# A change to a kernel

A Trainium2 kernel in Tile. Each change is traced through the code before it is run; then its result is given, and at the end why.

## The inputs

From the reference program:

~~~python
kernel_name = 'mk_prb_d2_jaxref_r4_730af6'
~~~

The reference program's inputs, by name, type and shape:

~~~text
L0_attn_x: float32 [1, 4096, 256]
L0_attn_W_q: float32 [256, 256]
L0_attn_W_k: float32 [256, 256]
L0_attn_W_v: float32 [256, 256]
L0_attn_W_g: float32 [256, 256]
L0_attn_W_o: float32 [256, 256]
L0_attn_log_decay: float32 [256]
L0_ffn_expert_sel: float32 [16, 256]
L0_ffn_keys: float32 [16, 256, 128]
L0_ffn_values: float32 [16, 128, 256]
L1_attn_Wg: float32 [4, 256, 256]
L1_attn_bg: float32 [4, 256]
L1_attn_Wv: float32 [4, 256, 256]
L1_attn_bv: float32 [4, 256]
L1_attn_Wd: float32 [4, 256, 256]
L1_attn_bd: float32 [4, 256]
L1_attn_gate_W: float32 [256, 4]
L1_ffn_gate_w: float32 [8, 256]
L1_ffn_gate_b: float32 [8]
L1_ffn_expert_bias: float32 [8]
L1_ffn_w1: float32 [8, 256, 1024]
L1_ffn_b1: float32 [8, 1024]
L1_ffn_w2: float32 [8, 1024, 256]
L1_ffn_b2: float32 [8, 256]
~~~

## The kernel

This version passes the check below. Parts that the changes do not touch are left out, as marked.

~~~python
from contextlib import ExitStack
from itertools import cycle, repeat
import numpy as np
import concourse.bass as bass
import concourse.tile as tile
from concourse import mybir
from concourse._compat import with_exitstack
from concourse.masks import make_identity, make_upper_triangular
F32 = mybir.dt.float32
I32 = mybir.dt.int32
AF = mybir.ActivationFunctionType
ALU = mybir.AluOpType
AX = mybir.AxisListType
P = 128
T, D = 4096, 256
DC = D // P
CHUNK = 32
TB = 512
NB = T // TB
HB = TB // 2
NT = TB // P
NTT = T // P
E0, H0 = 16, 128
EG = 4
SG = 2
QC = 32
SEVEN = 7
M = 4
E1, FF = 8, 1024
FC = FF // P
SL = 256
SN = SL // P
NF = (T - E1 * P) // SL
NU = (T + E1 * (P - 1)) // P - NF * SN
MU = T // P - NF * SN
NS = NF + NU
NC = T // SL
NG = M + E1
EPS = 1e-5
RG = T + P
PADS = E1 * RG
PE, SP, ACT, DVE, POOL = (getattr(mybir.EngineType, k) for k in ("PE", "SP", "Activation", "DVE", "Pool"))
@with_exitstack
def tile_two_layers(
    ctx: ExitStack,
    tc: tile.TileContext,
    x: bass.AP,
    w_qkgvo: bass.AP,
    log_decay: bass.AP,
    e_sel: bass.AP,
    e_keys: bass.AP,
# ... lines 52 to 59 left out
    w2: bass.AP,
    b2: bass.AP,
    out: bass.AP,
):
    nc = tc.nc
    const = ctx.enter_context(tc.tile_pool(name="const", bufs=1, side="left"))
    dram = ctx.enter_context(tc.tile_pool(name="dram", bufs=1, space=bass.MemoryType.DRAM))
    res = ctx.enter_context(tc.tile_pool(name="res", bufs=1, side="left"))
    small = ctx.enter_context(tc.tile_pool(name="small", bufs=2, side="left"))
    ident = const.tile([P, P], F32, name="ident")
    make_identity(nc, ident)
    before = const.tile([P, P], F32, name="before")
    make_upper_triangular(nc, before, val=1.0, diag=False)
    ones = const.tile([P, P], F32, name="ones")
    nc.gpsimd.memset(ones, 1.0)
    xs = {}
    def load_x(b):
        xs[b] = res.tile([P, NT, D], F32, name=f"x_{b}", tag="x", bufs=5)
        nc.sync.dma_start(out=xs[b], in_=x[b * TB : (b + 1) * TB, :].rearrange("(n p) d -> p n d", p=P))
    load_x(0)
    dec = const.tile([P, 1], F32, name="dec")
    nc.sync.dma_start(out=dec, in_=log_decay[0:1, 0:1].broadcast_to([P, 1]))
    nc.scalar.activation(dec, dec, AF.Sigmoid)
    step = const.tile([P, P], F32, name="step")
    nc.vector.tensor_scalar(step, ones, dec, None, ALU.mult)
    nc.vector.memset(step.rearrange("p (g c) -> p g c", c=CHUNK)[:, :, 0:1], 0.0)
    mask = const.tile([P, P], F32, name="mask")
    nc.vector.tensor_tensor_scan(mask, step, ident, 0.0, ALU.mult, ALU.add)
    last = res.tile([P, M, DC], F32, name="last")
    iota = const.tile([P, NC], I32, name="iota")
    nc.gpsimd.iota(iota, pattern=[[1, NC]], base=0, channel_multiplier=0)
    count = const.tile([P, NC], F32, name="count")
    nc.vector.tensor_copy(count, iota)
    rank = const.tile([P, E1], F32, name="rank")
    nc.vector.tensor_scalar(rank, count[:, :E1], -1.0, float(E1), ALU.mult, ALU.add)
    ids = const.tile([P, NTT], I32, name="ids")
    nc.gpsimd.iota(ids, pattern=[[P, NTT]], base=0, channel_multiplier=1)
    region = const.tile([P, E1], F32, name="region")
    nc.vector.tensor_scalar(region, count[:, :E1], float(RG), None, ALU.mult)
    run = const.tile([P, E1], F32, name="run")
    nc.vector.tensor_copy(run, region)
    keep = const.tile([P, E1, NT], F32, name="keep")
    nc.vector.memset(keep, 1.0)
    nc.vector.memset(keep[:, :, 0:1], 0.0)
    pad = const.tile([P, D + 1], F32, name="pad")
    nc.gpsimd.memset(pad, 0.0)
    nc.gpsimd.memset(pad[:, D : D + 1].bitcast(I32), T)
    sel_d = [dram.tile([E0, TB], F32, name=f"sel_d_{b}") for b in range(NB)]
    comb_d = [dram.tile([M, TB], F32, name=f"comb_d_{b}") for b in range(NB)]
    xs_d = dram.tile([PADS + SL, D + 1], F32, name="xs_d")
    base_d = dram.tile([T + 1, D], F32, name="base_d")
    def inverse_root(y, var):
        v = small.tile([P, NT], F32, name="v_eps")
        nc.vector.tensor_scalar(v, var, EPS, None, ALU.add)
        bits = small.tile([P, NT], I32, name="bits")
        nc.vector.tensor_scalar(bits, v.bitcast(I32), 1, None, ALU.logical_shift_right)
        nc.vector.tensor_scalar(y.bitcast(I32), bits, -1.0, float(0x5F3759DF), ALU.mult, ALU.add)
        s = small.tile([P, NT], F32, name="newton")
        for _ in range(4):
            nc.vector.scalar_tensor_tensor(s, y, -0.5, y, ALU.mult, ALU.mult)
            nc.vector.tensor_mul(s, s, v)
            nc.vector.scalar_tensor_tensor(y, s, 1.5, y, ALU.add, ALU.mult)
    def layernorm(xt, xn, mv, rstd):
        st = small.tile([P, NT, nc.vector.BN_STATS_DIM], F32, name="st")
        for n in range(NT):
            nc.vector.bn_stats(st[:, n, :], xt[:, n, :])
            nc.vector.bn_aggr(mv[:, n, :], st[:, n, :])
            if n == NT // 2 - 1:
                yield
        inverse_root(rstd, mv[:, :, 1])
        yield
        for n in range(NT):
            nc.vector.tensor_scalar(
                xn[:, n, :D], xt[:, n, :], mv[:, n, 0:1], rstd[:, n : n + 1], ALU.subtract, ALU.mult
            )
    def transposed(ps, banks, dst, src):
        for c in range(DC):
            pt = ps.tile([P, TB], F32, name="pt", tag=next(banks))
            for n in range(NT):
                nc.tensor.transpose(pt[:, n * P : (n + 1) * P], src[:, n, c * P : (c + 1) * P], ident)
            nc.scalar.copy(dst[:, c, :], pt)
            yield
    def first_max(wk, lg, nt, k, name):
        top = wk.tile([P, nt], F32, name=f"top_{name}")
        nc.vector.tensor_reduce(top, lg, AX.X, ALU.max)
        oh = wk.tile([P, nt, k], F32, name=f"oh_{name}")
        nc.vector.tensor_tensor(oh, lg, top.unsqueeze(2).broadcast_to([P, nt, k]), ALU.is_equal)
        nc.vector.tensor_tensor(oh, oh, rank[:, E1 - k :].unsqueeze(1).broadcast_to([P, nt, k]), ALU.mult)
        lead = wk.tile([P, nt], F32, name=f"lead_{name}")
        nc.vector.tensor_reduce(lead, oh, AX.X, ALU.max)
        nc.vector.tensor_tensor(oh, oh, lead.unsqueeze(2).broadcast_to([P, nt, k]), ALU.is_equal)
        return top, oh
    bs = const.tile([P, 3, M, DC], F32, name="bs")
    scan_only = ctx.enter_context(ExitStack())
    sums_only = ctx.enter_context(ExitStack())
    psc1 = ctx.enter_context(tc.tile_pool(name="ps_scan", bufs=1, space=bass.MemoryType.PSUM))
    xn1T = {}
    def blocks(pool, src, name, tag, eng, bufs=2):
        w = pool.tile([P, SG, SEVEN, P], F32, name=name, tag=tag, bufs=bufs)
        for k in range(2):
            for q in range(SG):
                eng.dma_start(out=w[:, q, 2 * k : 2 * k + 2, :], in_=src[k][:, q])
        return w
    def weight_sums(w, eng):
        a11, a12, a21, a22, s4, s2, s3 = (w[:, :, k, :] for k in range(SEVEN))
        eng.tensor_sub(s3, a11, a21)
        eng.tensor_add(a21, a21, a22)
        eng.tensor_sub(s2, a21, a11)
        eng.tensor_sub(s4, a12, s2)
    def column_sums(pool, xT, name, bufs):
        t = pool.tile([P, 4, HB], F32, name=name, tag="sums", bufs=bufs)
        b11, b12, b21, b22 = (xT[:, c, h * HB : (h + 1) * HB] for c in range(DC) for h in range(2))
        nc.gpsimd.tensor_sub(t[:, 0, :], b12, b11)
        nc.gpsimd.tensor_sub(t[:, 1, :], b22, t[:, 0, :])
        nc.gpsimd.tensor_sub(t[:, 2, :], b22, b12)
        nc.gpsimd.tensor_sub(t[:, 3, :], b21, t[:, 1, :])
        return b11, b21, b22, t[:, 3, :], t[:, 0, :], t[:, 1, :], t[:, 2, :]
    def seven(name, w, cols, z, bank, keep):
        def product(k, to, start):
            at = (0, 1, 4, 3, 2, 5, 6)[k - 1]
            for q in range(SG):
                nc.tensor.matmul(
                    to[:, q, :], w[:, q, at, :], cols[k - 1], start=start and q == 0, stop=True,
                    skip_group_check=True,
                )
        px, py = bank(f"px_{name}"), bank(f"py_{name}")
        product(1, px, True)
        product(2, py, True)
        u1 = keep(f"u1_{name}")
        nc.scalar.copy(u1, px)
        nc.vector.tensor_add(z[0][:, :, :HB], py, u1)
        yield
        product(6, px, False)
        pv = bank(f"pv_{name}")
        product(7, pv, True)
        u2 = keep(f"u2_{name}")
        nc.scalar.copy(u2, px)
        yield
        product(5, px, False)
# ... lines 199 to 207 left out
    PAIRS = [p for m in range(0, M, 2) for p in (((2, m), (2, m + 1)), ((0, m), (1, m)), ((0, m + 1), (1, m + 1)))]
    CHUNKS = 4
    UNITS = len(PAIRS) * CHUNKS
    wsum_d = [dram.tile([P, SG, SEVEN, P], F32, name=f"wsum_d_{s}") for s in range(len(PAIRS))]
    wraw_d = [dram.tile([P, SG, 4, P], F32, name=f"wraw_d_{s}") for s in range(len(PAIRS))]
    scan_w, cols1, pieces = {}, {}, []
    FIRST_PLAIN = (NB - 2) * len(PAIRS) + len(PAIRS) // 2
    def pair(s):
        (i, m), (j, n) = PAIRS[s]
        w = w_scan[:, i : j + 1, m] if m == n else w_scan[:, i, m : n + 1]
        return [w[:, :, :, ec * P : (ec + 1) * P] for ec in range(DC)]
    def scan_weights(i):
        if i in scan_w or i >= NB * len(PAIRS):
            return
        s = i % len(PAIRS)
        if i >= FIRST_PLAIN:
            scan_w[i] = sk.tile([P, SG, 4, P], F32, name=f"wr_{i}", tag="wset", bufs=2)
            nc.sync.dma_start(out=scan_w[i], in_=wraw_d[s])
        else:
            scan_w[i] = sk.tile([P, SG, SEVEN, P], F32, name=f"ws_{i}", tag="wset", bufs=2)
            nc.sync.dma_start(out=scan_w[i], in_=wsum_d[s])
    def scan_sums():
        with tc.tile_pool(name="stage", bufs=1, side="left") as stage:
            w = {}
            for s in range(len(PAIRS) + 2):
                if s < len(PAIRS):
                    w[s] = blocks(stage, pair(s), f"wst_{s}", f"wst_{s}", nc.sync, 1)
                if 0 <= s - 1 < len(PAIRS):
                    nc.sync.dma_start(out=wraw_d[s - 1], in_=w[s - 1][:, :, :4, :])
                if s >= 2:
                    weight_sums(w[s - 2], nc.gpsimd)
                    nc.gpsimd.dma_start(out=wsum_d[s - 2], in_=w[s - 2])
                yield
    def activate(z, src, s, ec, lo, hi):
        for q, (i, m) in enumerate(PAIRS[s]):
            nc.scalar.activation(
                z[ec][:, q, lo:hi], src[:, q, :], AF.Tanh if i == 1 else AF.Sigmoid, bias=bs[:, i, m, ec : ec + 1]
            )
    banks = cycle(("px", "py", "pv"))
    def bank_of(i, name):
        return name if i % 2 or name == "pv" else {"px": "py", "py": "px"}[name]
    def plain(i, z, b, s):
        w = scan_w[i]
        for ec in range(DC):
            for q, (k, m) in enumerate(PAIRS[s]):
                p = psc1.tile([P, TB], F32, name=f"p_{i}_{ec}_{q}", tag=next(banks))
# ... lines 254 to 261 left out
    def scans(b):
        acc = sk.tile([P, DC, TB], F32, name=f"acc1_{b}", tag="acc1", bufs=2)
        sums[b] = acc
        decays = None
        def decay(z, ec):
            nc.vector.tensor_scalar(z[ec], z[ec], 0.998, 0.001, ALU.mult, ALU.add)
        def gate(z, ec, alone):
            (nc.gpsimd if alone else nc.vector).tensor_mul(z[ec][:, 1, :], z[ec][:, 0, :], z[ec][:, 1, :])
        def scan(z, a, m, ec):
            h = z[ec][:, 1, :]
            state = last[:, m, ec : ec + 1]
            nc.vector.tensor_tensor_scan(h, a[ec][:, m % 2, :], h, 0.0 if b == 0 else state, ALU.mult, ALU.add)
            if b + 1 < NB:
                nc.gpsimd.tensor_copy(state, h[:, TB - 1 : TB])
        def weigh(z, m, ec):
            w, h = z[ec][:, 0, :], z[ec][:, 1, :]
            if m == 0:
                nc.vector.tensor_mul(acc[:, ec, :], h, cb[m])
            else:
                nc.vector.tensor_mul(w, h, cb[m])
                nc.vector.tensor_add(acc[:, ec, :], acc[:, ec, :], w)
# ... lines 283 to 297 left out
        for s in range(len(PAIRS)):
# ... lines 299 to 302 left out
            z = [
                sk.tile([P, SG, TB], F32, name=f"z_{i}_{ec}", tag="za" if is_decay else "zg", bufs=4)
                for ec in range(DC)
            ]
            if is_decay:
                for _, m in PAIRS[s]:
                    cb[m] = sk.tile([P, TB], F32, name=f"cb_{b}_{m}", tag="cb", bufs=4)
                    nc.sync.dma_start(out=cb[m], in_=comb_d[b][m : m + 1, :].broadcast_to([P, TB]))
            if i >= FIRST_PLAIN:
                for _ in plain(i, z, b, s):
# ... lines 313 to 316 left out
            else:
                it = seven(
                    f"s{i}", scan_w[i], cols1[b], z,
                    lambda n, i=i: psc1.tile([P, SG, HB], F32, name=n, tag=bank_of(i, n[:2])),
                    lambda n: su.tile([P, SG, HB], F32, name=n, tag="u", bufs=4),
# ... lines 322 to 331 left out
                px = next(it)
                activate(z, px, s, 0, HB, TB)
                next(it)
                rest_of(it)
                if s + 1 == len(PAIRS):
                    cols1.pop(b)
                def end(z=z, s=s):
                    activate(z, z[1], s, 1, 0, TB)
                    follow(z, s)
                late.append(end)
# ... lines 342 to 346 left out
    def room(name):
        return psc1.tile([P, 2, D], F32, name=name, tag=bank_of(steps_done // CHUNKS, "py"))
    def scans_out(b):
        acc = sums.pop(b)
        for k in range(NT // 2):
            if k:
                yield
            pt = room(f"pt1_{b}_{k}")
            for i in range(2):
                for ec in range(DC):
                    n = 2 * k + i
                    nc.tensor.transpose(
                        pt[:, i, ec * P : (ec + 1) * P], acc[:, ec, n * P : (n + 1) * P], ident
                    )
            nc.vector.tensor_add(xs[b][:, 2 * k : 2 * k + 2, :], xs[b][:, 2 * k : 2 * k + 2, :], pt)
        nc.gpsimd.dma_start(out=base_d[b * TB : (b + 1) * TB, :].rearrange("(n p) d -> p n d", p=P), in_=xs[b])
        yield 0
    def all_scans():
        for b in range(NB):
            yield from scans(b)
    HALF = (1, 2, 2, 1, 1, 2, 2, 1)
    SCANS_AT = [(0,) * E0, (0,) * len(HALF) + HALF] + [HALF + HALF] * (NB - 2)
    scan_steps = all_scans()
    steps_done = 0
    def scan_step(k=1):
        nonlocal steps_done
        for _ in range(k):
            if finished and steps_done % CHUNKS == 2 and next(finished[0], 0) == 0:
                finished.pop(0)
            n = 2 if len(pieces) > 4 else 1
            due = pieces[:n]
            del pieces[:n]
            next(scan_steps)
            steps_done += 1
            for piece in due:
                piece()
    def rest_of(it):
        for _ in it:
            pass
    filled, written = [], []
    def apart(dma, others, reason):
        for other in others:
            tc.declare_no_dep(dma.ins, other.ins, reason=reason)
        others.append(dma)
    ctx.enter_context(tc.manual_schedule(engines={PE, SP, ACT, DVE}))
    with ExitStack() as l0:
        wp = l0.enter_context(tc.tile_pool(name="w0", bufs=1, side="right"))
        wk = l0.enter_context(tc.tile_pool(name="work0", bufs=1, side="right"))
        ps = l0.enter_context(tc.tile_pool(name="ps0", bufs=1, space=bass.MemoryType.PSUM))
        pacc = l0.enter_context(tc.tile_pool(name="pacc", bufs=2, space=bass.MemoryType.PSUM))
        third = cycle(("b", "c", "a"))
        spare = repeat("c")
        es = wp.tile([P, DC, QC], F32, name="es")
        nc.gpsimd.memset(es, 0.0)
        nc.sync.dma_start(out=es[:, :, :E0], in_=e_sel)
        def load_w(i, pool, **kw):
            w = pool.tile([P, DC, D], F32, name=f"w5_{i}", **kw)
            nc.sync.dma_start(out=w, in_=w_qkgvo[i])
            return w
        wq, wkk = (load_w(i, wk, tag="selb", bufs=3) for i in (0, 1))
        wg, wv, wo = (load_w(i, wp) for i in (2, 3, 4))
        load_x(1)
        keys, vals, ksum_d = {}, {}, []
        def key_sums(i):
            g = i % (E0 // EG)
            if i in keys or i >= NB * (E0 // EG):
                return
            if i < E0 // EG:
                group = e_keys[:, g * EG : (g + 1) * EG].rearrange("p (q i) c h -> p q i c h", i=2)
                keys[i] = blocks(wp, [group[:, :, k] for k in range(2)], f"keys_{i}", "keys", nc.sync)
                ksum_d.append(dram.tile([P, SG, SEVEN, H0], F32, name=f"ksum_d_{g}"))
                if i > 1:
                    first_sums(i)
            else:
                keys[i] = wp.tile([P, SG, SEVEN, H0], F32, name=f"keys_{i}", tag="keys", bufs=2)
                nc.sync.dma_start(out=keys[i], in_=ksum_d[g])
        def first_sums(i):
            weight_sums(keys[i], nc.gpsimd if i else nc.vector)
            nc.gpsimd.dma_start(out=ksum_d[i], in_=keys[i])
        def values(i):
            g = i % (E0 // EG)
            if i in vals or i >= NB * (E0 // EG):
                return
            vals[i] = wp.tile([P, EG, D], F32, name=f"vals_{i}", tag="vals", bufs=2)
            nc.sync.dma_start(out=vals[i], in_=e_vals[:, g * EG : (g + 1) * EG])
        for i in range(2):
            key_sums(i)
            values(i)
        gate_w_sb = const.tile([P, DC, QC], F32, name="gate_w_sb")
        nc.gpsimd.memset(gate_w_sb, 0.0)
        nc.sync.dma_start(out=gate_w_sb[:, :, :NG], in_=w_gate)
        gbias = const.tile([P, 2, E1], F32, name="gbias")
        nc.sync.dma_start(out=gbias[:, 0, :], in_=gate_b.broadcast_to([P, E1]))
        nc.sync.dma_start(out=gbias[:, 1, :], in_=expert_bias.broadcast_to([P, E1]))
        def load_late():
            nc.gpsimd.dma_start(out=bs, in_=b_scan)
            for n in range(SN):
                nc.gpsimd.dma_start(out=xs_d[PADS + n * P : PADS + (n + 1) * P, :], in_=pad)
            nc.gpsimd.dma_start(out=base_d[T : T + 1, :], in_=pad[0:1, :D])
        wqk = wp.tile([P, DC, D], F32, name="wqk")
        def fold():
            raw = []
            for j, w in enumerate((wq, wkk)):
                r = wk.tile([P, DC, D], F32, name=f"raw_{j}", tag=f"proj{j}")
                pt = ps.tile([P, DC, D], F32, name=f"ptw_{j}", tag=next(third))
                for ec in range(DC):
                    for c in range(DC):
                        nc.tensor.transpose(
                            pt[:, ec, c * P : (c + 1) * P], w[:, c, ec * P : (ec + 1) * P], ident
                        )
                nc.vector.tensor_copy(r, pt)
                raw.append(r)
            pw = ps.tile([P, DC, D], F32, name="pw", tag=next(third))
            for c in range(DC):
                for ec in range(DC):
                    nc.tensor.matmul(
                        pw[:, c, :], raw[0][:, ec, c * P : (c + 1) * P], raw[1][:, ec, :],
                        start=(ec == 0), stop=(ec == DC - 1),
                    )
            nc.vector.tensor_copy(wqk, pw)
        def quarters(to, w, xT):
            for c in range(DC):
                for n in range(NT):
                    nc.tensor.matmul(
                        to[n * QC : (n + 1) * QC, :], w[:, c, :], xT[:, c, n * P : (n + 1) * P],
                        start=(c == 0), stop=(c == DC - 1), tile_position=(0, n * QC),
                    )
        def norm0(b, out):
            xn = wk.tile([P, NT, D], F32, name=f"xn_{b}", tag="xn")
            mv = small.tile([P, NT, 2], F32, name="mv")
            rstd = small.tile([P, NT], F32, name="rstd")
            yield from layernorm(xs[b], xn, mv, rstd)
            yield
            xnT = wk.tile([P, DC, TB], F32, name=f"xnT_{b}", tag="xnT", bufs=2)
            yield from transposed(ps, third if b == 0 else spare, xnT, xn)
            for n in range(NT):
                nc.gpsimd.tensor_add(xs[b][:, n, :], xs[b][:, n, :], xn[:, n, :])
            psel = ps.tile([P, P], F32, name=f"psel_{b}", tag=next(third if b == 0 else spare))
            quarters(psel, es, xnT)
            sel = wk.tile([P, P], F32, name=f"sel_{b}", tag="sel", bufs=1)
            nc.scalar.activation(sel, psel, AF.Sigmoid)
            for n in range(NT):
                nc.sync.dma_start(out=sel_d[b][:, n * P : (n + 1) * P], in_=sel[n * QC : n * QC + E0, :])
            out[b] = xnT
            yield
        def attention0(b, xnT):
            proj = []
            banks = cycle(("b", "c", "a"))
            for i, w in enumerate((wqk, wg)):
                t = wk.tile([P, DC, TB], F32, name=f"proj{i}_{b}", tag=f"proj{i}")
                for ec in range(DC):
                    pp = ps.tile([P, TB], F32, name=f"pp{i}_{b}_{ec}", tag=next(banks))
                    for c in range(DC):
                        nc.tensor.matmul(
                            pp, w[:, c, ec * P : (ec + 1) * P], xnT[:, c, :], start=(c == 0), stop=(c == DC - 1)
                        )
                    if i == 1:
                        nc.scalar.activation(t[:, ec, :], pp, AF.Sigmoid)
                    else:
                        nc.scalar.copy(t[:, ec, :], pp)
                proj.append(t)
            yT, gT = proj
            pst = ps.tile([P, NT, P], F32, name=f"pst_{b}", tag=next(banks))
            for n in range(NT):
                for c in range(DC):
                    nc.tensor.matmul(
                        pst[:, n, :], xnT[:, c, n * P : (n + 1) * P], yT[:, c, n * P : (n + 1) * P],
                        start=(c == 0), stop=(c == DC - 1),
                    )
            sT = wk.tile([P, NT, P], F32, name=f"sT_{b}", tag="sT")
            nc.vector.tensor_tensor(sT, pst, mask.unsqueeze(1).broadcast_to([P, NT, P]), ALU.mult)
            v = wk.tile([P, NT, D], F32, name=f"v_{b}", tag="proj0")
            for h in range(NT // 2):
                pv = ps.tile([P, 2, D], F32, name=f"pv_{b}_{h}", tag=next(banks))
                for k in range(2):
                    n = 2 * h + k
                    for c in range(DC):
                        nc.tensor.matmul(
                            pv[:, k, :], xnT[:, c, n * P : (n + 1) * P], wv[:, c, :],
                            start=(c == 0), stop=(c == DC - 1),
                        )
                nc.scalar.copy(v[:, 2 * h : 2 * h + 2, :], pv)
            yield
            for ec in range(DC):
                po = ps.tile([P, TB], F32, name=f"po_{b}_{ec}", tag="bc"[ec])
                for n in range(NT):
                    nc.tensor.matmul(
                        po[:, n * P : (n + 1) * P], v[:, n, ec * P : (ec + 1) * P], sT[:, n, :], start=True, stop=True
                    )
                nc.vector.tensor_tensor(gT[:, ec, :], po, gT[:, ec, :], ALU.mult)
            yield gT
        def selection(b, g):
            sb = []
            for i in range(2):
                t = wk.tile([P, SG, TB], F32, name=f"selb_{b}_{g}_{i}", tag="selb", bufs=3)
                nc.sync.dma_start(
                    out=t,
                    in_=sel_d[b][g * EG : (g + 1) * EG, :]
                    .rearrange("(q i) t -> i q t", i=2)[i].partition_broadcast(P),
                )
                sb.append(t)
            return sb
        NB_G = E0 // EG
        def experts0(b, cols, selb0, att, beside):
            acc = [pacc.tile([P, 2, D], F32, name=f"acc_{b}_{h}", tag="acc") for h in range(NT // 2)]
            rs = {}
            def scores(g):
                selb = selb0 if g == 0 else selection(b, g)
                r = [wk.tile([P, SG, TB], F32, name=f"rs_{b}_{g}_{i}", tag="rs", bufs=3) for i in range(2)]
                rs[g] = r
                def selected(i, src, lo, hi):
                    nc.vector.scalar_tensor_tensor(
                        r[i][:, :, lo:hi], src, 0.0, selb[i][:, :, lo:hi], ALU.max, ALU.mult
                    )
                it = seven(
                    f"{b}_{g}", keys.pop(NB_G * b + g), cols, r,
                    lambda n: ps.tile([P, SG, HB], F32, name=n, tag={"px": "a", "py": "c", "pv": "b"}[n[:2]]),
                    lambda n: wk.tile([P, SG, HB], F32, name=n, tag=n[:2]),
# ... lines 565 to 579 left out
            def into(n, lhsT, rhs, first, stop):
                nc.tensor.matmul(
                    acc[n // 2][:, n % 2, :], lhsT, rhs, start=first and n % 2 == 0, stop=stop, skip_group_check=True
                )
            def gated(n):
                for c in range(DC):
                    into(n, og[:, c, n * P : (n + 1) * P], wo[:, c, :], c == 0, False)
# ... lines 587 to 615 left out
        def norm1(b):
            xn = wk.tile([P, NT, D + 1], F32, name=f"xn1_{b}", tag="xn1")
            mv = small.tile([P, NT, 2], F32, name="mv")
            rstd = small.tile([P, NT], F32, name="rstd")
            rest_of(layernorm(xs[b], xn, mv, rstd))
            nc.gpsimd.tensor_copy(xn[:, :, D : D + 1].bitcast(I32), ids[:, b * NT : (b + 1) * NT].unsqueeze(2))
            yield
            xn1T[b] = sk.tile([P, DC, TB], F32, name=f"xn1T_{b}", tag="xn1T", bufs=2)
            side = spare if b + 1 < NB else third
            yield from transposed(ps, side, xn1T[b], xn)
            if b * len(PAIRS) < FIRST_PLAIN:
                cols1[b] = column_sums(su, xn1T[b], f"sums1_{b}", 2)
            pg = ps.tile([P, P], F32, name=f"pg_{b}", tag=next(side))
            quarters(pg, gate_w_sb, xn1T[b])
            gl = small.tile([P, P], F32, name="gl")
            nc.vector.tensor_copy(gl, pg)
            yield
            pl = ps.tile([P, NT, QC], F32, name=f"pl_{b}", tag=next(side))
            nc.tensor.transpose(pl.rearrange("p n e -> p (n e)"), gl, ident)
            lg = small.tile([P, NT, NG], F32, name="lg")
            nc.vector.tensor_copy(lg, pl[:, :, :NG])
            for k in range(2):
                nc.vector.tensor_tensor(
                    lg[:, :, M:], lg[:, :, M:], gbias[:, k, :].unsqueeze(1).broadcast_to([P, NT, E1]), ALU.add
                )
            v1, oh1 = first_max(small, lg[:, :, :M], NT, M, "m1")
            rest = small.tile([P, NT, M], F32, name="rest")
            nc.vector.scalar_tensor_tensor(rest, oh1, -3.0e38, lg[:, :, :M], ALU.mult, ALU.add)
            yield
            v2, oh2 = first_max(small, rest, NT, M, "m2")
            ex = small.tile([P, NT], F32, name="ex")
            nc.vector.tensor_sub(ex, v2, v1)
            yield
            den = small.tile([P, NT], F32, name="den")
            nc.scalar.activation(den, ex, AF.Sigmoid, scale=-1.0)
            nc.scalar.activation(ex, ex, AF.Sigmoid)
            comb = small.tile([P, M, NT], F32, name="comb")
            comb_v = comb.rearrange("p m n -> p n m")
            nc.vector.tensor_tensor(comb_v, oh1, den.unsqueeze(2).broadcast_to([P, NT, M]), ALU.mult)
            nc.vector.tensor_tensor(oh2, oh2, ex.unsqueeze(2).broadcast_to([P, NT, M]), ALU.mult)
            nc.vector.tensor_add(comb_v, comb_v, oh2)
            _, oh = first_max(small, lg[:, :, M:], NT, E1, "e")
            yield
            pct = ps.tile([P, P + 2 * NT * E1], F32, name=f"pct_{b}", tag=next(side))
            nc.tensor.transpose(pct[: M * NT, :P], comb.rearrange("p m n -> p (m n)"), ident)
            pr = pct[:, P:].rearrange("p (k n e) -> p k n e", k=2, n=NT)
            for k, w in enumerate((before, ones)):
                nc.tensor.matmul(
                    pr[:, k].rearrange("p n e -> p (n e)"), w, oh.rearrange("p n e -> p (n e)"), start=True, stop=True
                )
            combT = small.tile([M * NT, P], F32, name="combT")
            nc.vector.tensor_copy(combT, pct[: M * NT, :P])
            nc.sync.dma_start(out=comb_d[b].rearrange("m (n p) -> (m n) p", p=P), in_=combT)
            prs = small.tile([P, 2, NT, E1], F32, name="prs")
            nc.vector.tensor_copy(prs, pr)
            tot = prs[:, 1].rearrange("p n e -> p e n")
            upto = small.tile([P, E1, NT], F32, name="upto")
            nc.vector.tensor_copy(upto, tot)
            nc.vector.tensor_tensor_scan(
                upto.rearrange("p e n -> p (e n)"), keep.rearrange("p e n -> p (e n)"),
                upto.rearrange("p e n -> p (e n)"), 0.0, ALU.mult, ALU.add,
            )
            nc.vector.tensor_sub(tot, upto, tot)
            nc.vector.tensor_tensor(tot, tot, run.unsqueeze(2).broadcast_to([P, E1, NT]), ALU.add)
            row = small.tile([P, NT, E1], F32, name="row")
            nc.vector.tensor_add(row, prs[:, 0], prs[:, 1])
            nc.vector.tensor_mul(row, row, oh)
            pos = small.tile([P, NT], F32, name="pos")
            nc.vector.tensor_reduce(pos, row, AX.X, ALU.add)
            pos_i = small.tile([P, NT], I32, name="pos_i")
            nc.vector.tensor_copy(pos_i, pos)
            nc.vector.tensor_add(run, run, upto[:, :, NT - 1])
            for n in range(NT):
                to = nc.gpsimd.indirect_dma_start(
                    out=xs_d, out_offset=bass.IndirectOffsetOnAxis(ap=pos_i[:, n : n + 1], axis=0),
                    in_=xn[:, n, :], in_offset=None,
                )
                apart(to, filled, "tokens' rows differ")
            yield
        xnT = {}
        first = l0.enter_context(ExitStack())
        first.enter_context(tc.manual_schedule(engines={POOL}))
        rest_of(norm0(0, xnT))
        fold()
        for i in range(2):
            first_sums(i)
        for b in range(NB):
            cols = column_sums(wk, xnT[b], f"sums_{b}", 1)
            selb0 = selection(b, 0)
            if b > 0:
                back = norm1(b - 1)
                next(back)
            att = attention0(b, xnT[b])
            next(att)
            if b == 0:
                load_late()
            beside = {e: [] for e in range(E0)}
            if b + 2 < NB:
                beside[8].append(lambda b=b: load_x(b + 2))
            for e, k in enumerate(SCANS_AT[b]):
                if k:
                    beside[e].append(lambda k=k: scan_step(k))
            if b > 0:
                for e in (0, 1, 2, 3, 4, 5, 6):
                    beside[e].append(lambda: next(back))
            if b + 1 < NB:
                ahead = norm0(b + 1, xnT)
                for e in (5, 7, 8, 9, 10, 13):
                    beside[e].append(lambda: next(ahead))
# ... lines 725 to 731 left out
            if b == 0:
                first.close()
                rest_of(kept)
                sk = scan_only.enter_context(tc.tile_pool(name="scan", bufs=1, side="left"))
                su = sums_only.enter_context(tc.tile_pool(name="scan_sums", bufs=1, side="left"))
        l0_ps, between = ps, repeat("a")
        def room(name):
            return l0_ps.tile([P, 2, D], F32, name=name, tag=next(between))
        third = cycle("bc")
        back = norm1(NB - 1)
        next(back)
        scan_step(5)
        next(back)
        next(back)
        next(back)
        scan_step(1)
        next(back)
        scan_step(2)
        next(back)
        scan_step(1)
        next(back)
        scan_step(3)
        rest_of(back)
        scan_step(3)
    sums_only.close()
    table_only = ctx.enter_context(ExitStack())
    tb = table_only.enter_context(tc.tile_pool(name="table", bufs=1, side="left"))
    wk = ctx.enter_context(tc.tile_pool(name="work1", bufs=1, side="right"))
    ps = ctx.enter_context(tc.tile_pool(name="ps1", bufs=5, space=bass.MemoryType.PSUM))
    def room(name):
        return ps.tile([P, 2, D], F32, name=name, tag="ps")
    run_i = const.tile([P, E1], I32, name="run_i")
    nc.vector.tensor_copy(run_i, run)
    def fill():
        for e in range(E1):
            r = nc.sync.value_load(run_i[0:1, e : e + 1], min_val=e * RG, max_val=e * RG + T)
            to = nc.sync.dma_start(out=xs_d[bass.ds(r, P), :], in_=pad)
            apart(to, filled, "an expert's next rows are no token's")
            if e % 2:
                yield
    ends_filled = fill()
    cnt = tb.tile([P, E1], F32, name="cnt")
    nc.vector.tensor_sub(cnt, run, region)
    half = tb.tile([P, NC], F32, name="half")
    nc.vector.tensor_scalar(half, count[:, :NC], float(SL), float(P), ALU.mult, ALU.add)
    above = tb.tile([P, E1, NC], F32, name="above")
    nc.vector.tensor_tensor(
        above, cnt.unsqueeze(2).broadcast_to([P, E1, NC]), half.unsqueeze(1).broadcast_to([P, E1, NC]), ALU.is_gt
    )
    could = tb.tile([P, E1], F32, name="could")
    nc.vector.tensor_reduce(could, above, AX.X, ALU.add)
    ends = tb.tile([P, 2, E1], F32, name="ends")
    nc.vector.tensor_tensor_scan(ends[:, 0, :], ones[:, :E1], could, 0.0, ALU.mult, ALU.add)
    slots = tb.tile([P, 2, E1], F32, name="slots")
    nc.vector.tensor_sub(slots[:, 0, :], ends[:, 0, :], could)
    nc.vector.tensor_scalar(slots[:, 0, :], slots[:, 0, :], float(NF), None, ALU.min)
    nc.vector.tensor_scalar(ends[:, 0, :], ends[:, 0, :], float(NF), None, ALU.min)
    nc.vector.tensor_sub(slots[:, 0, :], ends[:, 0, :], slots[:, 0, :])
    nc.vector.scalar_tensor_tensor(slots[:, 1, :], could, float(SL), cnt, ALU.mult, ALU.is_lt)
    nc.vector.tensor_sub(could, could, slots[:, 0, :])
    nc.vector.scalar_tensor_tensor(slots[:, 1, :], could, float(SN), slots[:, 1, :], ALU.mult, ALU.add)
    nc.vector.tensor_tensor_scan(ends[:, 1, :], ones[:, :E1], slots[:, 1, :], 0.0, ALU.mult, ALU.add)
    next(ends_filled)
    scan_step(3)
    past = tb.tile([P, NS, E1], F32, name="past")
    for k, lo, n in ((0, 0, NF), (1, NF, NU)):
        nc.vector.tensor_tensor(
            past[:, lo : lo + n, :], ends[:, k, :].unsqueeze(1).broadcast_to([P, n, E1]),
            count[:, :n].unsqueeze(2).broadcast_to([P, n, E1]), ALU.is_le,
        )
    owner = tb.tile([P, NS], F32, name="owner")
    nc.vector.tensor_reduce(owner, past, AX.X, ALU.add)
    nc.vector.tensor_scalar(owner, owner, float(E1 - 1), None, ALU.min)
    owner_i = const.tile([P, NS], I32, name="owner_i")
    nc.vector.tensor_copy(owner_i, owner)
    next(ends_filled)
    scan_step(3)
    lead = tb.tile([P, 2, E1], F32, name="lead")
    nc.vector.tensor_sub(lead, slots, ends)
    nc.vector.scalar_tensor_tensor(lead[:, 0, :], lead[:, 0, :], float(SL), region, ALU.mult, ALU.add)
    nc.vector.scalar_tensor_tensor(lead[:, 1, :], lead[:, 1, :], float(P), region, ALU.mult, ALU.add)
    nc.vector.scalar_tensor_tensor(lead[:, 1, :], slots[:, 0, :], float(SL), lead[:, 1, :], ALU.mult, ALU.add)
    more = tb.tile([P, 2, E1 - 1], F32, name="more")
    nc.vector.tensor_sub(more, lead[:, :, 1:], lead[:, :, : E1 - 1])
    part = tb.tile([P, NS, E1 - 1], F32, name="part")
    for k, lo, n in ((0, 0, NF), (1, NF, NU)):
        nc.vector.tensor_tensor(
            part[:, lo : lo + n, :], past[:, lo : lo + n, : E1 - 1],
            more[:, k, :].unsqueeze(1).broadcast_to([P, n, E1 - 1]), ALU.mult,
        )
    at = tb.tile([P, NS], F32, name="at")
    nc.vector.tensor_reduce(at, part, AX.X, ALU.add)
    nc.vector.scalar_tensor_tensor(at[:, :NF], count[:, :NF], float(SL), at[:, :NF], ALU.mult, ALU.add)
    nc.vector.scalar_tensor_tensor(at[:, NF:], count[:, :NU], float(P), at[:, NF:], ALU.mult, ALU.add)
    nc.vector.tensor_tensor(at[:, NF:], at[:, NF:], lead[:, 1, 0:1].broadcast_to([P, NU]), ALU.add)
    none = tb.tile([P, NS], F32, name="none")
    nc.vector.tensor_scalar(none, at, -1.0, float(PADS), ALU.mult, ALU.add)
    nc.vector.tensor_mul(none, none, past[:, :, E1 - 1])
    nc.vector.tensor_add(at, at, none)
    at_i = const.tile([P, NS], I32, name="at_i")
    nc.vector.tensor_copy(at_i, at)
    used_i = const.tile([P, 1], I32, name="used_i")
    nc.vector.tensor_copy(used_i, ends[:, 1, E1 - 1 :])
    sets = {}
    def places(pool, **kinds):
        for name, (shape, n) in kinds.items():
            sets.setdefault(name, [])
            sets[name].append([pool.tile(shape, F32, name=f"{name}_{len(sets[name])}_{k}") for k in range(n)])
    def placed(name):
        return lambda j: sets[name][0][j % len(sets[name][0])] if j < NF else sets[name][1][j % len(sets[name][1])]
    w1p, w2p, b1p, b2p, xrp, xTp, brp = (placed(k) for k in ("w1p", "w2p", "b1p", "b2p", "xrp", "xTp", "brp"))
    places(
        wk, w1p=([P, DC, FF], 3), w2p=([P, FC, D], 3), b1p=([P, FC], 3), b2p=([P, D], 3),
        xrp=([P, SN, D + 1], 4), xTp=([P, DC, SL], 2), brp=([P, SN, D], 2),
    )
    places(wk, xrp=([P, 1, D + 1], 4), xTp=([P, DC, P], 2), brp=([P, 1, D], 2))
    def parts(j):
        return SN if j < NF else 1
    def weights(j):
        e = nc.sync.value_load(owner_i[0:1, j : j + 1], min_val=0, max_val=E1 - 1)
        nc.sync.dma_start(out=w1p(j), in_=w1[bass.ds(e, 1)].rearrange("o p c f -> p (o c) f"))
        nc.sync.dma_start(out=w2p(j), in_=w2[bass.ds(e, 1)].rearrange("o p c d -> p (o c) d"))
        nc.sync.dma_start(out=b1p(j), in_=b1[bass.ds(e, 1)].rearrange("o p c -> p (o c)"))
        nc.sync.dma_start(out=b2p(j), in_=b2[bass.ds(e, 1), :].broadcast_to([P, D]))
    def slot_rows(j):
        r = nc.sync.value_load(at_i[0:1, j : j + 1], min_val=0, max_val=PADS)
        nc.sync.dma_start(
            out=xrp(j)[:, : parts(j), :],
            in_=xs_d[bass.ds(r, parts(j) * P), :].rearrange("(n p) d -> p n d", p=P),
        )
    def token(j, n):
        return bass.IndirectOffsetOnAxis(ap=xrp(j)[:, n, D : D + 1].bitcast(I32), axis=0)
    def base_rows(j):
        for n in range(parts(j)):
            nc.gpsimd.indirect_dma_start(out=brp(j)[:, n, :], out_offset=None, in_=base_d, in_offset=token(j, n))
    def slot(j):
# ... lines 868 to 870 left out
        px = ps.tile([P, DC, sn * P], F32, name=f"px_{j}", tag="ps")
# ... lines 872 to 879 left out
        hT = wk.tile([P, FC, sn * P], F32, name=f"hT_{j}", tag="hT", bufs=2)
        for f in range(FC):
            ph = ps.tile([P, sn * P], F32, name=f"ph_{j}_{f}", tag="ps")
# ... lines 883 to 892 left out
        y = wk.tile([P, sn, D], F32, name=f"y_{j}", tag="y", bufs=3)
        for n in range(sn):
            py = ps.tile([P, D], F32, name=f"py_{j}_{n}", tag="ps")
# ... lines 896 to 924 left out
    for j in range(NS):
# ... lines 926 to 939 left out
        if j == 0:
            table_only.close()
            scan_only.close()
            tl = ctx.enter_context(tc.tile_pool(name="tails", bufs=1, side="left"))
# ... lines 944 to 955 left out
def _laid_out(inputs):
    a = {k: np.asarray(v) for k, v in inputs.items()}
    def rows(w):
        w = w.reshape(*w.shape[:-2], -1, P, w.shape[-1])
        return np.swapaxes(w, -3, -2)
# ... lines 961 to 980 left out
def kernel(**inputs):
# ... lines 982 to 985 left out
    for name, a in _laid_out(inputs).items():
        a = np.ascontiguousarray(a)
        arrays[f"in_{name}_dram"] = a
        args.append(
            nc.dram_tensor(f"in_{name}_dram", a.shape, mybir.dt.from_np(a.dtype), kind="ExternalInput").ap()
        )
    args.append(nc.dram_tensor("out_dram", (T, D), F32, kind="ExternalOutput").ap())
# ... lines 993 to 997 left out
~~~

## The check

Each version is built for the chip and then run in the instruction-level simulator with its race detector on. The run must end, and the outputs must be finite and agree with the reference within bounds. A version can fail by a data race, a semaphore race, a deadlock, NaN or inf, wrong values, a read of memory that it has not written, or a refusal by the build. The simulator fills memory that was never written with NaN and refuses most reads of bytes that still belong to an earlier tile. Tile gives a tile its slot at its first write; tiles of one tag take their slots in the order in which the code first writes them, while other ready work may be reordered; a deadlock over slots is found when the kernel is built.

## Change 1, to the kernel above

~~~diff
--- before.py
+++ after.py
@@ -66,6 +66,7 @@
     dram = ctx.enter_context(tc.tile_pool(name="dram", bufs=1, space=bass.MemoryType.DRAM))
     res = ctx.enter_context(tc.tile_pool(name="res", bufs=1, side="left"))
     small = ctx.enter_context(tc.tile_pool(name="small", bufs=2, side="left"))
+    ctx.enter_context(tc.manual_schedule(engines={PE, SP, ACT, DVE}))
     ident = const.tile([P, P], F32, name="ident")
     make_identity(nc, ident)
     before = const.tile([P, P], F32, name="before")
@@ -73,18 +74,20 @@
     ones = const.tile([P, P], F32, name="ones")
     nc.gpsimd.memset(ones, 1.0)
     xs = {}
-    def load_x(b):
+    def load_x(b, parts=1):
         xs[b] = res.tile([P, NT, D], F32, name=f"x_{b}", tag="x", bufs=5)
-        nc.sync.dma_start(out=xs[b], in_=x[b * TB : (b + 1) * TB, :].rearrange("(n p) d -> p n d", p=P))
-    load_x(0)
+        rows = x[b * TB : (b + 1) * TB, :].rearrange("(n p) d -> p n d", p=P)
+        for n in range(0, NT, NT // parts):
+            nc.sync.dma_start(out=xs[b][:, n : n + NT // parts, :], in_=rows[:, n : n + NT // parts, :])
+    load_x(0, NT)
     dec = const.tile([P, 1], F32, name="dec")
-    nc.sync.dma_start(out=dec, in_=log_decay[0:1, 0:1].broadcast_to([P, 1]))
-    nc.scalar.activation(dec, dec, AF.Sigmoid)
     step = const.tile([P, P], F32, name="step")
-    nc.vector.tensor_scalar(step, ones, dec, None, ALU.mult)
-    nc.vector.memset(step.rearrange("p (g c) -> p g c", c=CHUNK)[:, :, 0:1], 0.0)
     mask = const.tile([P, P], F32, name="mask")
-    nc.vector.tensor_tensor_scan(mask, step, ident, 0.0, ALU.mult, ALU.add)
+    def decay_mask():
+        nc.scalar.activation(dec, dec, AF.Sigmoid)
+        nc.vector.tensor_scalar(step, ones, dec, None, ALU.mult)
+        nc.vector.memset(step.rearrange("p (g c) -> p g c", c=CHUNK)[:, :, 0:1], 0.0)
+        nc.vector.tensor_tensor_scan(mask, step, ident, 0.0, ALU.mult, ALU.add)
     last = res.tile([P, M, DC], F32, name="last")
     iota = const.tile([P, NC], I32, name="iota")
     nc.gpsimd.iota(iota, pattern=[[1, NC]], base=0, channel_multiplier=0)
@@ -115,7 +118,7 @@
         nc.vector.tensor_scalar(bits, v.bitcast(I32), 1, None, ALU.logical_shift_right)
         nc.vector.tensor_scalar(y.bitcast(I32), bits, -1.0, float(0x5F3759DF), ALU.mult, ALU.add)
         s = small.tile([P, NT], F32, name="newton")
-        for _ in range(4):
+        for _ in range(3):
             nc.vector.scalar_tensor_tensor(s, y, -0.5, y, ALU.mult, ALU.mult)
             nc.vector.tensor_mul(s, s, v)
             nc.vector.scalar_tensor_tensor(y, s, 1.5, y, ALU.add, ALU.mult)
@@ -388,7 +391,6 @@
         for other in others:
             tc.declare_no_dep(dma.ins, other.ins, reason=reason)
         others.append(dma)
-    ctx.enter_context(tc.manual_schedule(engines={PE, SP, ACT, DVE}))
     with ExitStack() as l0:
         wp = l0.enter_context(tc.tile_pool(name="w0", bufs=1, side="right"))
         wk = l0.enter_context(tc.tile_pool(name="work0", bufs=1, side="right"))
@@ -396,15 +398,16 @@
         pacc = l0.enter_context(tc.tile_pool(name="pacc", bufs=2, space=bass.MemoryType.PSUM))
         third = cycle(("b", "c", "a"))
         spare = repeat("c")
+        def load_w(i, pool, eng, **kw):
+            w = pool.tile([P, DC, D], F32, name=f"w5_{i}", **kw)
+            eng.dma_start(out=w, in_=w_qkgvo[i])
+            return w
+        wq, wkk = (load_w(i, wk, nc.scalar, tag="selb", bufs=3) for i in (0, 1))
+        nc.scalar.dma_start(out=dec, in_=log_decay[0:1, 0:1].broadcast_to([P, 1]))
         es = wp.tile([P, DC, QC], F32, name="es")
         nc.gpsimd.memset(es, 0.0)
         nc.sync.dma_start(out=es[:, :, :E0], in_=e_sel)
-        def load_w(i, pool, **kw):
-            w = pool.tile([P, DC, D], F32, name=f"w5_{i}", **kw)
-            nc.sync.dma_start(out=w, in_=w_qkgvo[i])
-            return w
-        wq, wkk = (load_w(i, wk, tag="selb", bufs=3) for i in (0, 1))
-        wg, wv, wo = (load_w(i, wp) for i in (2, 3, 4))
+        wg, wv, wo = (load_w(i, wp, nc.sync) for i in (2, 3, 4))
         load_x(1)
         keys, vals, ksum_d = {}, {}, []
         def key_sums(i):
@@ -454,7 +457,7 @@
                         nc.tensor.transpose(
                             pt[:, ec, c * P : (c + 1) * P], w[:, c, ec * P : (ec + 1) * P], ident
                         )
-                nc.vector.tensor_copy(r, pt)
+                nc.scalar.copy(r, pt)
                 raw.append(r)
             pw = ps.tile([P, DC, D], F32, name="pw", tag=next(third))
             for c in range(DC):
@@ -463,7 +466,7 @@
                         pw[:, c, :], raw[0][:, ec, c * P : (c + 1) * P], raw[1][:, ec, :],
                         start=(ec == 0), stop=(ec == DC - 1),
                     )
-            nc.vector.tensor_copy(wqk, pw)
+            nc.scalar.copy(wqk, pw)
         def quarters(to, w, xT):
             for c in range(DC):
                 for n in range(NT):
@@ -471,23 +474,36 @@
                         to[n * QC : (n + 1) * QC, :], w[:, c, :], xT[:, c, n * P : (n + 1) * P],
                         start=(c == 0), stop=(c == DC - 1), tile_position=(0, n * QC),
                     )
-        def norm0(b, out):
-            xn = wk.tile([P, NT, D], F32, name=f"xn_{b}", tag="xn")
-            mv = small.tile([P, NT, 2], F32, name="mv")
-            rstd = small.tile([P, NT], F32, name="rstd")
-            yield from layernorm(xs[b], xn, mv, rstd)
-            yield
-            xnT = wk.tile([P, DC, TB], F32, name=f"xnT_{b}", tag="xnT", bufs=2)
-            yield from transposed(ps, third if b == 0 else spare, xnT, xn)
+        def residual(b, xn):
             for n in range(NT):
                 nc.gpsimd.tensor_add(xs[b][:, n, :], xs[b][:, n, :], xn[:, n, :])
-            psel = ps.tile([P, P], F32, name=f"psel_{b}", tag=next(third if b == 0 else spare))
+        def chosen(b, xnT, bank):
+            psel = ps.tile([P, P], F32, name=f"psel_{b}", tag=bank)
             quarters(psel, es, xnT)
             sel = wk.tile([P, P], F32, name=f"sel_{b}", tag="sel", bufs=1)
             nc.scalar.activation(sel, psel, AF.Sigmoid)
             for n in range(NT):
                 nc.sync.dma_start(out=sel_d[b][:, n * P : (n + 1) * P], in_=sel[n * QC : n * QC + E0, :])
-            out[b] = xnT
+        def norm0(b, out):
+            xn = wk.tile([P, NT, D], F32, name=f"xn_{b}", tag="xn")
+            mv = small.tile([P, NT, 2], F32, name="mv")
+            rstd = small.tile([P, NT], F32, name="rstd")
+            out[b] = xnT = wk.tile([P, DC, TB], F32, name=f"xnT_{b}", tag="xnT", bufs=2)
+            yield from layernorm(xs[b], xn, mv, rstd)
+            yield
+            if b == 0:
+                fold()
+                decay_mask()
+                pt = [ps.tile([P, TB], F32, name=f"pt_{c}", tag=next(third)) for c in range(DC)]
+                for n in range(NT):
+                    for c in range(DC):
+                        nc.tensor.transpose(pt[c][:, n * P : (n + 1) * P], xn[:, n, c * P : (c + 1) * P], ident)
+                nc.scalar.copy(xnT[:, 0, :], pt[0])
+                nc.vector.tensor_copy(xnT[:, 1, :], pt[1])
+            else:
+                yield from transposed(ps, spare, xnT, xn)
+            residual(b, xn)
+            chosen(b, xnT, next(third if b == 0 else spare))
             yield
         def attention0(b, xnT):
             proj = []
@@ -696,7 +712,6 @@
         first = l0.enter_context(ExitStack())
         first.enter_context(tc.manual_schedule(engines={POOL}))
         rest_of(norm0(0, xnT))
-        fold()
         for i in range(2):
             first_sums(i)
         for b in range(NB):
@@ -740,17 +755,17 @@
         third = cycle("bc")
         back = norm1(NB - 1)
         next(back)
-        scan_step(5)
+        scan_step(4)
         next(back)
         next(back)
-        next(back)
-        scan_step(1)
         next(back)
         scan_step(2)
         next(back)
         scan_step(1)
         next(back)
-        scan_step(3)
+        scan_step(1)
+        next(back)
+        scan_step(4)
         rest_of(back)
         scan_step(3)
     sums_only.close()
~~~

### Trace

1. Hunks in order.
 - `manual_schedule` for PE, SP, ACT and DVE is entered just after the `small` pool instead of just before `l0`. It now covers the constants.
 - `load_x` gains `parts`; block 0 arrives in 4 DMAs into `xs[0]` (tag `x`).
 - `dec`, `step`, `mask`: the load moves to ACT's queue inside `l0`, and the compute moves into `decay_mask()`.
 - Newton iterations go from 4 to 3.
 - `load_w` takes an engine; `wq`, `wkk` (tag `selb`) are loaded by ACT, ahead of `es`.
 - `fold` evacuates with `nc.scalar.copy`.
 - `norm0` is split into `residual` and `chosen`; for b=0 it calls `fold` and `decay_mask`, then transposes into two banks. `out[b]` is set early.
 - The outer `fold()` call is removed.
 - The tail changes how `scan_step` and `next(back)` alternate.

2. Does the split load cover everything? `range(0, NT, NT // parts)` with NT=4: parts=4 gives n=0,1,2,3, each slice `n : n+1`; parts=1 gives only n=0, slice 0:4. The destination is [P,1,256] or [P,4,256], and `rows` is sliced the same way. All four rows of `xs[0]` are written before `bn_stats(st[:, n, :], xt[:, n, :])`, which depends on its own slice. The four DMAs write disjoint bytes, so nothing needs ordering among them. Closed.

3. Is `dec` written before it is read? The writer is `nc.scalar.dma_start(out=dec, ...)`. The first reader is the sigmoid in `decay_mask`, called from `norm0(0, ...)`, later in the code. Being on the same ACT queue would not suffice: the Trainium skill's DMA page says the completion semaphore is the ordering to rely on. Tile tracks the read after write on `dec` and emits that wait. `step` is then written by DVE from `ones` (a Pool memset), column 0 of each 32-group is zeroed, and the scan writes `mask`. The only printed reader is `attention0`, first run at `next(att)` after `rest_of(norm0(0, xnT))`. Closed.

4. Can the earlier manual order block itself on the constants? DVE order: `count` (waits for a Pool iota), `rank`, `region`, `run`, two `keep` memsets, then `layernorm`. The Pool work there (`ident`, `before`, `ones`, iotas, `pad`) reads no DVE result in the printed lines. SP issues four x loads, then `es`, which waits for `nc.gpsimd.memset(es, 0.0)`, a Pool write with no input. ACT begins with three loads into fresh tiles. The bodies of the mask helpers are not printed. No cycle is visible.

5. Tag `selb`, bufs=3. First writes: `wq` slot 0, `wkk` slot 1, then `selection(0, 0)` takes slot 2 and slot 0. The second selection tile waits for the end of `wq`, whose last reader is the transposes in `fold`. `fold` now runs inside `norm0(0)`, before `selb0 = selection(b, 0)`. Moving the loads to ACT leaves the first-write order alone. Closed.

6. Names: does `norm0` find `fold`, `decay_mask` and `wqk`? `wqk` and `fold` are defined before `norm0`; `decay_mask` belongs to the enclosing function. `load_w` precedes its use, and `wk`, `wp` precede it. `xnT` inside `norm0` is a local tile, while `out` is the dictionary. All resolve.

7. PSUM banks for b=0, cycle b, c, a: `ptw_0` b, `ptw_1` c, `pw` a, `pt_0` b, `pt_1` c, `psel` a. Each [P,2,256] or [P,512] F32 tile is 2048 bytes, one bank. PE order: eight transposes, four `pw` matmuls, eight transposes, `quarters`. ACT order: copy `raw_0`, copy `raw_1`, copy `wqk`, sigmoid of `dec`, copy `xnT` chunk 0, sigmoid `sel`. `pt_0` needs only the `raw_0` copy; `pt_1` the `raw_1` copy; `psel` the `wqk` copy. Each releasing copy stands earlier in ACT's order than anything depending on the new tile. Could the interleaved `pt[c]` transposes clear each other? They are in different banks, and these transposes accumulate nothing. Then ACT reads b while DVE reads c: different banks, so no collision. No cycle here.

8. In `pw`, the groups c=0 and c=1 share one bank, but run one after the other: ec=0 starts, ec=1 finishes, then the next c at disjoint columns. A later `first_mm` clears bits, not data, as the Trainium skill's PSUM page states. Only the evacuating engine changed, and ScalarE may read PSUM and write SBUF.

9. Tags `proj0`, `proj1`: `raw_0`, `raw_1` are read by `pw`, before `proj0_0` in `attention0`. The default slot count in `wk` is 1 for each tag; the readers precede the next writer in the code. `xnT_b`, bufs=2, is now named earlier, but a slot comes at first write, which is still the evacuation after the transposes. Does the early `out[b]` mislead a reader? `xnT[b+1]` is read only in the next trip. Closed.

10. Yield count for b>0: `layernorm` 2, one after it, `transposed` 2, one last: 6. The hooks are 5,7,8,9,10,13: 6 calls. Unchanged.

11. POOL order in `first`: `residual` adds after `xn` is written and `layernorm` has read `xs`, then the key sums, then `column_sums`. PE's `quarters` needs `xnT` and `es`, neither from `residual`. No wait runs backwards.

12. Newton accuracy. The seed's relative error is about 3.4e-2; the step gives 1.5e², so 1.8e-3, 4.7e-6, 3.3e-11. The seed's integer arithmetic in fp32 rounds by at most tens of units of 2^-23, which is negligible beside 3.4e-2. After three steps only fp32 rounding remains, so layernorm is equal up to rounding.

13. Tail counts. `next(back)`: old 1+3+1+1+1=7, new 1+3+1+1+1=7, with the scans after calls 1, 4, 5, 6, 7. Scans: old 5+1+2+1+3+3=15, new 4+2+1+1+4+3 = 15. `SCANS_AT` gives 12+6·24=156 earlier steps. Before `rest_of(back)`, 156+4+2+1+1+4=168=7·24, so blocks 0 to 6 are done, and block 7's first step follows the write of `comb_d[7]` and `xn1T[7]`. `norm1` has 8 yields, so 7 calls do not exhaust it.

14. Do shifted scans collide over PSUM? `norm1` uses b and c, `room` uses a, scans use `px`, `py`, `pv`. Each `norm1` PSUM tile is evacuated in its own segment (`pt`, `pg`, `pl`, `pct`). The order among scan steps is unchanged. Parts of `scans`, `follow` and `plain` are left out, so any other coupling to `norm1` is not visible.

15. Weighing: no fault was found. The riskiest new access is the ACT-loaded `dec` and `wq`/`wkk` with `fold` ahead of the block 0 transposes in banks b, c, a. It is closed by the tracked DMA waits and by the evacuating `nc.scalar.copy(r, pt)` standing ahead of every dependant. The remaining doubt is the wider manual order over unseen helpers. The forecast is a pass.

Verdict before the run: it passes the check (chance of passing: 89 in 100).

### Result

The version passed the check. It also gave the right result on a Trainium2 chip.

## Why change 1 passed

A near version produced NaN or inf:

~~~text
NonfiniteError: comb_d_7_122 has 65536 nan elements, 100%
~~~

From that version to this one:

~~~diff
--- before.py
+++ after.py
@@ -762,5 +762,5 @@
         scan_step(2)
         next(back)
-        scan_step(2)
+        scan_step(1)
         next(back)
         scan_step(1)
@@ -768,5 +768,5 @@
         scan_step(4)
         rest_of(back)
-        scan_step(2)
+        scan_step(3)
     sums_only.close()
     table_only = ctx.enter_context(ExitStack())
~~~

The riskiest place is the tail, where scan steps are shared out around `norm1(NB - 1)`. That generator yields eight times and stores `comb_d[7]` only after its seventh yield, so the store runs in `rest_of(back)`. Earlier blocks take 12 + 6·24 = 156 steps. This version takes 4 + 2 + 1 + 1 + 4 = 12 before `rest_of(back)`, which makes 168 = 7·24, exactly blocks 0 to 6 at `UNITS` = 24 steps a block.

The near version has `scan_step(2)` where this one has `scan_step(1)`, so 13 steps come first. Step 169 opens block 7, whose first pair is `((2, 0), (2, 1))`, a decay pair, and it loads `comb_d[b][m : m + 1, :].broadcast_to([P, TB])` before anything in program order has written that tensor. Such a load fills 128·512 = 65536 elements, the count in `comb_d_7_122 has 65536 nan elements, 100%`. Moving one step behind `rest_of(back)`, as `scan_step(3)`, keeps the total at 15.

The rule comes from the code and the check: Tile orders a read only after writes already issued, and unwritten memory holds NaN. On a chip the load would likely return old bytes (not run).

The trace in hindsight. Step 13 decided it: "156+4+2+1+1+4=168=7·24" recounts, as do the 7 calls against 8 yields, and the near version shows that one more step breaks it. Step 13 did not say that 168 leaves no slack, and its 24 steps per block rest on `CHUNKS`, `PAIRS` and the left-out body of `scans`; the message fits that count. Step 14 left open an unseen coupling of scan steps to `norm1`, and step 4 the wider manual order over unseen mask helpers. The pass settles both for the simulated schedule, and the chip run also gave the right result.

To carry over. When generator steps are redistributed around a producer, count the consumer's cumulative steps at the point where the producer's store is issued, and check that the first step that reads the stored tensor comes after it.
